# A change to a kernel

A Trainium2 kernel in raw Bass for eight cores. Each change is traced through the code before it is run; then its result is given, and at the end why.

## The inputs

From the reference program:

~~~python
kernel_name = 'mk_sandwich_d1_jaxref_2048_acc702'
def setup_inputs(seed: int = 0):
    np.random.seed(seed)
    _w = jnp.asarray
    def _L0_attn_setup():
        import jax, jax.numpy as jnp
        import numpy as np
        B, L, C, K = (4, 1024, 32, 64)
        key = jax.random.key(seed)
        k1, k2, k3, k4, k5 = jax.random.split(key, 5)
        scale = 1.0 / np.sqrt(K)
        return {'x': jax.random.normal(k1, (B, L, C * K), dtype=jnp.float32), 'Wqkv': jax.random.normal(k2, (C, K, 3 * K), dtype=jnp.float32) * scale, 'bqkv': jax.random.normal(k3, (C, 3 * K), dtype=jnp.float32) * 0.02, 'Wout': jax.random.normal(k4, (K, K), dtype=jnp.float32) * scale, 'bout': jax.random.normal(k5, (K,), dtype=jnp.float32) * 0.02}
    _L0_attn_in = _L0_attn_setup()
    def _L0_ffn_setup():
        import jax, jax.numpy as jnp
        import numpy as np
        DIM_IN = 2048
        DIM_HIDDEN = 8192
        key = jax.random.key(seed)
        k_x, k_g, k_u, k_d = jax.random.split(key, 4)
        s_in = 1.0 / np.sqrt(DIM_IN)
        s_hid = 1.0 / np.sqrt(DIM_HIDDEN)
        x = jax.random.normal(k_x, (4, 2048, DIM_IN), dtype=jnp.float32)
        w_gate = jax.random.uniform(k_g, (DIM_HIDDEN, DIM_IN), jnp.float32, -s_in, s_in)
        w_up = jax.random.uniform(k_u, (DIM_HIDDEN, DIM_IN), jnp.float32, -s_in, s_in)
        w_down = jax.random.uniform(k_d, (DIM_IN, DIM_HIDDEN), jnp.float32, -s_hid, s_hid)
        return {'x': x, 'w_gate': w_gate, 'w_up': w_up, 'w_down': w_down}
    _L0_ffn_in = _L0_ffn_setup()
    _d = {
        "L0_attn_x": _L0_attn_in["x"],
        "L0_attn_Wqkv": _L0_attn_in["Wqkv"],
        "L0_attn_bqkv": _L0_attn_in["bqkv"],
        "L0_attn_Wout": _L0_attn_in["Wout"],
        "L0_attn_bout": _L0_attn_in["bout"],
        "L0_ffn_w_gate": _L0_ffn_in["w_gate"],
        "L0_ffn_w_up": _L0_ffn_in["w_up"],
        "L0_ffn_w_down": _L0_ffn_in["w_down"],
    }
    _x0 = _d["L0_attn_x"]
    _d["L0_attn_x"] = jax.random.normal(jax.random.fold_in(jax.random.key(seed), 1), (4, 4096, 2048), dtype=_x0.dtype)
    del _x0
    return _d
~~~

## The kernel

This version passes the check below.

~~~python
import numpy as np
import concourse.bass as bass
import concourse.mybir as mybir
from concourse.bass_utils import run_bass_kernel_spmd
F32 = mybir.dt.float32
BF16 = mybir.dt.bfloat16
AF = mybir.ActivationFunctionType
ALU = mybir.AluOpType
NCORES = 8
D = 2048
HID = 8192
TOK = 2048
TS = 64
NS = TOK // TS
STEPS = 8
NG = NS * STEPS
W = 512
SPW = W // TS
NW = TOK // W
NHT = HID // 128
NFT = D // 128
NDT = D // 128
EPS = 1e-5
INV = 1.0 / D
G0 = 70
GRP = 192
GU = 2 * NHT
WSLOTS = GRP // 3
FIRST = -2 * STEPS
END = G0 + NW * WSLOTS + 7
RING = 5
CAST_SEMS = 8
LNK = {3: 2, 2: 4, 1: 6}
G1 = G0 - 1
G2 = (G1 + 3) // 4 * 4
def window_slot(g):
    if g < G0 or g >= G0 + NW * WSLOTS:
        return None, None
    return (g - G0) // WSLOTS, (g - G0) % WSLOTS
def groups_of(g):
    w, m = window_slot(g)
    return [] if w is None else [(p, w, 3 * m + p) for p in range(3)]
def weighed_in(g):
    return g + 2 if g < G1 else g + 1
def context_in(g):
    return g + 3 if g < G1 else g + 2
def steps_in(slot_of, g):
    return [n for n in (g - 3, g - 2, g - 1) if 0 <= n < NG and slot_of(n) == g]
def es_buffer(g):
    return g % 4 if g < G2 else (g - G2) % 3
def es_users():
    prev = {}
    held = {}
    for g in range(NG):
        prev[g] = held.get(es_buffer(g))
        held[es_buffer(g)] = g
    return prev
def ln_subchunk(ln, s):
    c = s + 2 if ln == 1 else s - 1
    return c if 0 <= c < NS else None
def stat_uses():
    n = {}
    for g in range(FIRST, END):
        s, k = divmod(g, STEPS)
        for ln in (3, 2, 1):
            c = ln_subchunk(ln, s)
            if k == LNK[ln] and c is not None:
                n[ln, c] = len(n)
    return n
def pool_order():
    out = []
    nxt = 4
    for n in range(GRP):
        while nxt < NS and n >= (26 + 9.5 * (nxt - 4) if nxt <= 10 else 83 + 15 * (nxt - 10)):
            out.append(("x", nxt))
            nxt += 1
        out.append(("w", n))
    return out + [("x", s) for s in range(nxt, NS)]
def build_program():
    nc = bass.Bass("TRN2", target_bir_lowering=False)
    xH = nc.dram_tensor("xH", [NS * 128, NFT * TS], F32, kind="ExternalInput").ap()
    wgT = nc.dram_tensor("wgH", [HID, D], F32, kind="ExternalInput").ap()
    wuT = nc.dram_tensor("wuH", [HID, D], F32, kind="ExternalInput").ap()
    wdT = nc.dram_tensor("wdH", [HID, D], F32, kind="ExternalInput").ap()
    wqkv_d = nc.dram_tensor("wqkv", [128, 48 * 128], F32, kind="ExternalInput").ap()
    wout_d = nc.dram_tensor("wout4", [128, 128], F32, kind="ExternalInput").ap()
    bias_d = nc.dram_tensor("bias8", [8, 1024], F32, kind="ExternalInput").ap()
    ind_d = nc.dram_tensor("ind", [24, W], F32, kind="ExternalInput").ap()
    ident_d = nc.dram_tensor("ident", [128, 128], F32, kind="ExternalInput").ap()
    bo_d = nc.dram_tensor("bo", [128, 1], F32, kind="ExternalInput").ap()
    wc = nc.dram_tensor("wc", [GRP * 128, D], BF16, kind="Internal").ap()
    x2w = nc.dram_tensor("x2w", [NS * 128, NFT * TS], BF16, kind="Internal").ap()
    yT = nc.dram_tensor("yT", [D, TOK], F32, kind="ExternalOutput").ap()
    x2v = x2w.rearrange("(s p) c -> p s c", p=128)
    yTv = yT.rearrange("(f p) tok -> p f tok", p=128)
    A_ = nc.alloc_sbuf_tensor
    wqkv_sb = A_("wqkv_sb", [128, 48 * 128], BF16)
    wout_sb = A_("wout_sb", [128, 128], BF16)
    ones_sb = A_("ones_sb", [128, 128], BF16)
    ident_sb = A_("ident_sb", [128, 128], BF16)
    ind_sb = A_("ind_sb", [24, W], BF16)
    brow_sb = A_("brow_sb", [24, 1024], BF16)
    bo_sb = A_("bo_sb", [128, 1], F32)
    cst_sb = A_("cst_sb", [128, 2], F32)
    nc.const_aps.register(F32, EPS, cst_sb.ap()[:, 0:1])
    nc.const_aps.register(F32, 1.0, cst_sb.ap()[:, 1:2])
    w_sb = [A_(f"w_sb{i}", [128, 16 * 128], BF16) for i in range(RING)]
    xs_sb = A_("xs_sb", [128, 6 * NFT * TS], BF16)
    xn1_sb = [A_(f"xn1_sb{i}", [128, NFT * TS], BF16) for i in range(2)]
    kd_sb = [A_(f"kd_sb{i}", [128, 32 * TS], BF16) for i in range(2)]
    q_sb = [A_(f"q_sb{i}", [128, 16 * TS], BF16) for i in range(2)]
    v_sb = [A_(f"v_sb{i}", [128, 16 * TS], BF16) for i in range(2)]
    es_sb = [A_(f"es_sb{i}", [128, 2 * 32 * TS], BF16) for i in range(3)]
    zs_sb = A_("zs_sb", [128, 2 * 16 * TS], BF16)
    zf_sb = [A_(f"zf_sb{i}", [128, 2 * TS], BF16) for i in range(2)]
    rz_sb = [A_(f"rz_sb{i}", [128, 2 * TS], BF16) for i in range(2)]
    u_sb = A_("u_sb", [128, 2 * TS], BF16)
    msq_sb = A_("msq_sb", [128, TS], F32)
    var_sb = A_("var_sb", [128, TS], F32)
    a_sb = A_("a_sb", [128, TS], BF16)
    b_sb = A_("b_sb", [128, TS], BF16)
    xn2_sb = [A_(f"xn2_sb{i}", [128, NFT * W], BF16) for i in range(2)]
    gated_sb = A_("gated_sb", [128, NHT * W], BF16)
    e1_sb = A_("e1_sb", [128, W], F32)
    m_sb = [A_(f"m_sb{i}", [128, W], BF16) for i in range(2)]
    sq4_sb = A_("sq4_sb", [128, W], BF16)
    mean4_sb = A_("mean4_sb", [128, W], F32)
    var4_sb = A_("var4_sb", [128, W], F32)
    a4_sb = A_("a4_sb", [128, W], BF16)
    b4_sb = A_("b4_sb", [128, W], BF16)
    P_ = nc.alloc_psum_tensor
    fps = [P_(f"fps{i}", [128, W], F32) for i in range(4)]
    cps = [P_(f"cps{i}", [128, W], F32) for i in range(2)]
    qps = P_("qps", [128, W], F32)
    sps = P_("sps", [128, W], F32)
    xs = xs_sb.ap().rearrange("p (r f t) -> p r f t", r=6, f=NFT)
    gated = gated_sb.ap()
    x2r = gated[:, 16 * W:32 * W]
    x2rv = x2r.rearrange("p (s f t) -> p f s t", s=SPW, f=NFT)
    stage = gated[:, 32 * W:64 * W].bitcast(F32)
    es_bufs = [b.ap() for b in es_sb] + [gated[:, 56 * W:64 * W]]
    def es4(g):
        return es_bufs[es_buffer(g)].rearrange("p (j e t) -> p j e t", j=2, e=32)
    def jt(t):
        return t.rearrange("p (j t) -> p j t", t=TS)
    def over_f(row, n=NFT):
        return row.unsqueeze(1).broadcast_to([128, n, row.shape[-1]])
    sem = {n: nc.alloc_semaphore(n) for n in (
        "wqkv_in", "wout_in", "ind_in", "ident_in", "bias_in", "bo_in", "brow_in", "x2r_in",
        "ffn_mm", "z_mm", "ctx_mm", "qkv_mm", "stat_mm", "y2stat_mm",
        "act_chain", "exp_done", "rz_done", "sig_done", "y2_done", "sq4_done", "qkv_out",
        "ao_done", "sq_done", "msq_done", "rstd_done", "mean4_done", "ex4_done", "rstd4_done",
        "const_done", "brow_done", "dve_chain", "s_done", "z_done", "u_done", "p_done", "pre_done",
        "t1_done", "gated_done", "var_done", "stat_free", "x2_done", "xn2_done", "xn1_done",
        "var4_done", "fin_done")}
    for i in range(4):
        for n in ("x_in", "x2_out", "y_out"):
            sem[f"{n}{i}"] = nc.alloc_semaphore(f"{n}{i}")
    for i in range(RING):
        sem[f"w_in{i}"] = nc.alloc_semaphore(f"w_in{i}")
    for i in range(CAST_SEMS):
        sem[f"cast{i}"] = nc.alloc_semaphore(f"cast{i}")
    use = stat_uses()
    prev_user = es_users()
    def w_source(i):
        if i < GU:
            src = wgT if i % 2 == 0 else wuT
            return src[(i // 2) * 128:(i // 2 + 1) * 128, :]
        dt, qr = divmod(i - GU, 4)
        r0 = (qr * 16 + dt) * 128
        return wdT[r0:r0 + 128, :]
    with nc.Block() as block:
        @block.gpsimd
        def _(p):
            def load_x(s):
                if s >= 4:
                    p.wait_ge(sem[f"x2_out{s % 4}"], 16 * (s // 4))
                    p.wait_ge(sem["xn2_done"], s - 3)
                p.dma_start(out=xs[:, s % 4, :, :], in_=xH[s * 128:(s + 1) * 128, :]
                            ).then_inc(sem[f"x_in{s % 4}"], 16)
            load_x(0)
            p.dma_start(out=wqkv_sb.ap(), in_=wqkv_d).then_inc(sem["wqkv_in"], 16)
            p.dma_start(out=wout_sb.ap(), in_=wout_d).then_inc(sem["wout_in"], 16)
            p.dma_start(out=ident_sb.ap(), in_=ident_d).then_inc(sem["ident_in"], 16)
            p.dma_start(out=ind_sb.ap(), in_=ind_d).then_inc(sem["ind_in"], 16)
            for s in (1, 2, 3):
                load_x(s)
            for kind, n in pool_order():
                if kind == "x":
                    load_x(n)
                    continue
                b = n % CAST_SEMS
                if n >= CAST_SEMS:
                    p.wait_ge(sem[f"cast{b}"], 16 * (n // CAST_SEMS))
                p.dma_start(out=wc[n * 128:(n + 1) * 128, :], in_=w_source(n)
                            ).then_inc(sem[f"cast{b}"], 16)
            for b in range(CAST_SEMS):
                p.wait_ge(sem[f"cast{b}"], 16 * (GRP // CAST_SEMS))
            for b in range(4):
                p.wait_ge(sem[f"x_in{b}"], 16 * (NS // 4))
        @block.sync
        def _(s):
            def load_w(n):
                b = n % RING
                i = n % GRP
                if n >= RING:
                    s.wait_ge(sem["ffn_mm"], n - RING + 1)
                if n < GRP:
                    s.wait_ge(sem[f"cast{i % CAST_SEMS}"], 16 * (i // CAST_SEMS + 1))
                s.dma_start(out=w_sb[b].ap(), in_=wc[i * 128:(i + 1) * 128, :]
                            ).then_inc(sem[f"w_in{b}"], 16)
            def spill(c):
                s.wait_ge(sem["x2_done"], c + 1)
                s.dma_start(out=x2v[:, c, :], in_=xs[:, c % 4, :, :]
                            ).then_inc(sem[f"x2_out{c % 4}"], 16)
            def residual(w):
                for b in range(4):
                    s.wait_ge(sem[f"x2_out{b}"], 16 * 2 * (w + 1))
                s.wait_ge(sem["ffn_mm"], GRP * (w + 1))
                s.dma_start(out=x2r.rearrange("p (s c) -> p s c", s=SPW),
                            in_=x2v[:, SPW * w:SPW * (w + 1), :]).then_inc(sem["x2r_in"], 16)
            def store(w, b):
                s.wait_ge(sem["fin_done"], 4 * w + b + 1)
                s.dma_start(out=yTv[:, 4 * b:4 * b + 4, w * W:(w + 1) * W],
                            in_=stage[:, b * 4 * W:(b + 1) * 4 * W]
                            .rearrange("p (f t) -> p f t", f=4)).then_inc(sem[f"y_out{b}"], 16)
            s.dma_start(out=gated[0:8, 0:2048].bitcast(F32), in_=bias_d).then_inc(sem["bias_in"], 16)
            s.dma_start(out=bo_sb.ap(), in_=bo_d).then_inc(sem["bo_in"], 16)
            s.wait_ge(sem["brow_done"], 1)
            for part in range(3):
                s.dma_start(out=brow_sb.ap()[8 * part:8 * part + 8, :],
                            in_=gated[0:8, (4 + part) * 1024:(5 + part) * 1024]
                            ).then_inc(sem["brow_in"], 16)
            for g in range(0, END + 6):
                c, k = divmod(g - 13, STEPS)
                if k == 0 and 0 <= c < NS:
                    spill(c)
                w, m = divmod(g - G0, WSLOTS)
                if 1 <= w <= NW and 5 <= m <= 8:
                    store(w - 1, m - 5)
                for _, ww, i in groups_of(g + 2):
                    n = GRP * ww + i
                    load_w(n)
                    if ww >= 1 and i == RING - 1:
                        residual(ww - 1)
                if g == G0 + NW * WSLOTS:
                    residual(NW - 1)
            s.wait_ge(sem["bo_in"], 16)
            s.wait_ge(sem["brow_in"], 48)
            s.wait_ge(sem["x2r_in"], 16 * NW)
            for b in range(RING):
                s.wait_ge(sem[f"w_in{b}"], 16 * len(range(b, GRP * NW, RING)))
            for b in range(4):
                s.wait_ge(sem[f"x2_out{b}"], 16 * (NS // 4))
                s.wait_ge(sem[f"y_out{b}"], 16 * NW)
        @block.tensor
        def _(t):
            def gate_up(w, i):
                n = GRP * w + i
                h = i // 2
                t.wait_ge(sem[f"w_in{n % RING}"], 16 * (n // RING + 1))
                if i == 0:
                    t.wait_ge(sem["xn2_done"], SPW * (w + 1))
                if i >= 4:
                    t.wait_ge(sem["t1_done" if i % 2 == 0 else "gated_done"], w * NHT + h - 1)
                elif w and i < 2:
                    t.wait_ge(sem["y2_done"], NDT * w - 1 + i)
                elif w:
                    t.wait_ge(sem["mean4_done" if i == 2 else "ex4_done"], w)
                elif i >= 2:
                    t.wait_ge(sem["rz_done"], G1)
                for ft in range(NFT):
                    mm = t.matmul(out=fps[(i + 2) % 4].ap(),
                                  lhsT=w_sb[n % RING].ap()[:, ft * 128:(ft + 1) * 128],
                                  rhs=xn2_sb[w % 2].ap()[:, ft * W:(ft + 1) * W],
                                  start=(ft == 0), stop=(ft == NFT - 1))
                mm.then_inc(sem["ffn_mm"], 1)
            def down(w, i):
                n = GRP * w + i
                dt, qr = divmod(i - GU, 4)
                t.wait_ge(sem[f"w_in{n % RING}"], 16 * (n // RING + 1))
                if dt == 0:
                    t.wait_ge(sem["gated_done"], w * NHT + 16 * (qr + 1))
                if qr == 0 and dt == 0:
                    t.wait_ge(sem["t1_done"], w * NHT + NHT - 1)
                elif qr == 0 and dt == 1:
                    t.wait_ge(sem["gated_done"], w * NHT + NHT - 1)
                elif qr == 0:
                    t.wait_ge(sem["y2_done"], w * NDT + dt - 1)
                for sh in range(16):
                    h = 16 * qr + sh
                    mm = t.matmul(out=fps[2 + dt % 2].ap(),
                                  lhsT=w_sb[n % RING].ap()[:, sh * 128:(sh + 1) * 128],
                                  rhs=gated[:, h * W:(h + 1) * W],
                                  start=(h == 0), stop=(h == NHT - 1))
                mm.then_inc(sem["ffn_mm"], 1)
            def y2_stats(w, dt):
                n = w * NDT + dt
                if dt == 0:
                    t.wait_ge(sem["t1_done"], (w + 1) * NHT)
                    t.wait_ge(sem["gated_done"], (w + 1) * NHT)
                t.wait_ge(sem["y2_done"], n + 1)
                t.matmul(out=fps[0].ap(), lhsT=ones_sb.ap(),
                         rhs=xn2_sb[w % 2].ap()[:, dt * W:(dt + 1) * W],
                         start=(dt == 0), stop=(dt == NDT - 1), skip_group_check=True)
                t.wait_ge(sem["sq4_done"], n + 1)
                t.matmul(out=fps[1].ap(), lhsT=ones_sb.ap(), rhs=sq4_sb.ap(),
                         start=(dt == 0), stop=(dt == NDT - 1), skip_group_check=True
                         ).then_inc(sem["y2stat_mm"], 1)
            def ffn(w, i):
                if i < GU:
                    gate_up(w, i)
                else:
                    down(w, i)
                if i == 0 and w:
                    y2_stats(w - 1, NDT - 1)
                if i >= GU + 5 and (i - GU - 5) % 4 == 0:
                    y2_stats(w, (i - GU - 5) // 4)
            def context(g):
                c, k = divmod(g, STEPS)
                if g == 0:
                    t.wait_ge(sem["wout_in"], 16)
                if k == 0 and c:
                    t.wait_ge(sem["ao_done"], c)
                if g < G1:
                    t.wait_ge(sem["p_done"], g + 1)
                else:
                    t.wait_ge(sem["pre_done"], g - G1 + 1)
                halves = (0, 1) if g < G1 else (0,)
                for b in (0, 1):
                    for j in halves:
                        for par in (0, 1):
                            mm = t.matmul(
                                out=jt(cps[b].ap()[64 * par:64 * par + 64, :]),
                                lhsT=wout_sb.ap()[:, 64 * par:64 * par + 64],
                                rhs=es4(g)[:, j, 16 * b + par:16 * b + 16:2, :],
                                start=(k == 0 and j == 0),
                                stop=(k == STEPS - 1 and j == halves[-1]),
                                tile_position=(0, 64 * par), skip_group_check=True)
                mm.then_inc(sem["ctx_mm"], 1)
            def sum_z(g):
                if g == 0:
                    t.wait_ge(sem["ident_in"], 16)
                if g >= 2:
                    t.wait_ge(sem["rz_done"], g - 1)
                t.wait_ge(sem["exp_done"], g + 1)
                for e in range(32):
                    mm = t.matmul(out=jt(fps[g % 2].ap()[:, 0:2 * TS]), lhsT=ident_sb.ap(),
                                  rhs=es4(g)[:, :, e, :], start=(e == 0), stop=(e == 31))
                mm.then_inc(sem["z_mm"], 1)
            def qkv(c, k):
                n = 8 * c + k
                if n == 0:
                    t.wait_ge(sem["wqkv_in"], 16)
                    t.wait_ge(sem["ind_in"], 16)
                    t.wait_ge(sem["brow_in"], 48)
                if k == 0:
                    t.wait_ge(sem["xn1_done"], c + 1)
                if n:
                    t.wait_ge(sem["qkv_out"], n)
                x = jt(xn1_sb[c % 2].ap())
                t.matmul(out=qps.ap(), lhsT=brow_sb.ap()[:, k * 128:(k + 1) * 128], rhs=ind_sb.ap(),
                         start=True, stop=False, skip_group_check=True)
                for i in range(8):
                    out = qps.ap()[:, i * TS:(i + 1) * TS]
                    if k < 4:
                        cp, r0 = 8 * (k // 2) + i, 64 * (k % 2)
                        mm = t.matmul(out=out,
                                      lhsT=wqkv_sb.ap()[r0:r0 + 64, cp * 128:(cp + 1) * 128],
                                      rhs=x[r0:r0 + 64, cp, :], start=False, stop=(i == 7),
                                      tile_position=(r0, 0), skip_group_check=True)
                    else:
                        j = 8 * (k - 4) + i
                        mm = t.matmul(out=out, lhsT=wqkv_sb.ap()[:, (16 + j) * 128:(17 + j) * 128],
                                      rhs=x[:, j % 16, :], start=False, stop=(i == 7),
                                      skip_group_check=True)
                mm.then_inc(sem["qkv_mm"], 1)
            def stats(ln, c):
                n = use[ln, c]
                r = 4 if ln == 3 else c % 4
                if n:
                    t.wait_ge(sem["stat_free"], n)
                t.wait_ge(sem["sq_done"], n + 1)
                for ft in range(NFT):
                    mm = t.matmul(out=sps.ap()[:, 0:2 * TS].rearrange("p (a t) -> p a t", a=2),
                                  lhsT=ones_sb.ap(), rhs=xs[:, r:6:5 - r, ft, :],
                                  start=(ft == 0), stop=(ft == NFT - 1))
                mm.then_inc(sem["stat_mm"], 1)
            t.wait_ge(sem["const_done"], 1)
            for g in range(FIRST, END):
                s, k = divmod(g, STEPS)
                for p, w, i in groups_of(g):
                    if p == 0:
                        ffn(w, i)
                for n in steps_in(context_in, g):
                    context(n)
                if 0 <= g - 1 < G1:
                    sum_z(g - 1)
                if 0 <= s + 1 < NS:
                    qkv(s + 1, k)
                for p, w, i in groups_of(g):
                    if p == 1:
                        ffn(w, i)
                for ln in (3, 2, 1):
                    c = ln_subchunk(ln, s)
                    if k == LNK[ln] and c is not None:
                        stats(ln, c)
                for p, w, i in groups_of(g):
                    if p == 2:
                        ffn(w, i)
                if g == G0 + NW * WSLOTS:
                    y2_stats(NW - 1, NDT - 1)
        @block.scalar
        def _(a):
            chain = [0]
            def act(**kw):
                a.activation(**kw).then_inc(sem["act_chain"], 1)
                chain[0] += 1
                a.wait_ge(sem["act_chain"], chain[0])
            def silu(w, i):
                n = w * NHT + i // 2
                e1 = e1_sb.ap()
                a.wait_ge(sem["ffn_mm"], GRP * w + i + 1)
                if n:
                    a.wait_ge(sem["sig_done"], n)
                act(out=e1, in_=fps[(i + 2) % 4].ap(), func=AF.Exp, scale=-1.0)
                act(out=e1, in_=e1, func=AF.Ln, bias=1.0)
                if n >= 2:
                    a.wait_ge(sem["gated_done"], n - 1)
                a.activation(out=m_sb[n % 2].ap(), in_=e1, func=AF.Exp, scale=-1.0
                             ).then_inc(sem["sig_done"], 1)
            def y2_out(w, dt):
                n = w * NDT + dt
                y = xn2_sb[w % 2].ap()[:, dt * W:(dt + 1) * W]
                a.wait_ge(sem["ffn_mm"], GRP * w + GU + 4 * dt + 4)
                a.activation(out=y, in_=fps[2 + dt % 2].ap(), func=AF.Copy
                             ).then_inc(sem["y2_done"], 1)
                a.wait_ge(sem["y2_done"], n + 1)
                if n:
                    a.wait_ge(sem["y2stat_mm"], n)
                a.activation(out=sq4_sb.ap(), in_=y, func=AF.Square).then_inc(sem["sq4_done"], 1)
            def ffn(w, i):
                if i < GU:
                    if i % 2 == 0:
                        silu(w, i)
                elif (i - GU) % 4 == 3:
                    y2_out(w, (i - GU) // 4)
            def moments4(w):
                a.wait_ge(sem["y2stat_mm"], NDT * (w + 1))
                if w:
                    a.wait_ge(sem["fin_done"], 4 * w)
                a.activation(out=mean4_sb.ap(), in_=fps[0].ap(), func=AF.Copy, scale=INV
                             ).then_inc(sem["mean4_done"], 1)
                a.activation(out=var4_sb.ap(), in_=fps[1].ap(), func=AF.Copy, scale=INV
                             ).then_inc(sem["ex4_done"], 1)
            def rstd4(w):
                a.wait_ge(sem["var4_done"], w + 1)
                act(out=var4_sb.ap(), in_=var4_sb.ap(), func=AF.Ln, bias=EPS)
                a.activation(out=a4_sb.ap(), in_=var4_sb.ap(), func=AF.Exp, scale=-0.5
                             ).then_inc(sem["rstd4_done"], 1)
            def mean_sq(ln, c):
                n = use[ln, c]
                a.wait_ge(sem["stat_mm"], n + 1)
                a.activation(out=msq_sb.ap(), in_=sps.ap()[:, 0:TS], func=AF.Square, scale=INV
                             ).then_inc(sem["msq_done"], 1)
            def rstd(ln, c):
                n = use[ln, c]
                a.wait_ge(sem["var_done"], n + 1)
                act(out=var_sb.ap(), in_=var_sb.ap(), func=AF.Ln, bias=EPS)
                a.activation(out=a_sb.ap(), in_=var_sb.ap(), func=AF.Exp, scale=-0.5
                             ).then_inc(sem["rstd_done"], 1)
            def squares(ln, c):
                n = use[ln, c]
                r = 4 if ln == 3 else c % 4
                if ln == 1:
                    a.wait_ge(sem[f"x_in{r}"], 16 * (c // 4 + 1))
                elif ln == 2:
                    a.wait_ge(sem["x2_done"], c + 1)
                else:
                    a.wait_ge(sem["ao_done"], c + 1)
                if n:
                    a.wait_ge(sem["stat_mm"], n)
                a.activation(out=xs[:, 5, :, :], in_=xs[:, r, :, :], func=AF.Square
                             ).then_inc(sem["sq_done"], 1)
            def attn_out(c):
                a.wait_ge(sem["ctx_mm"], STEPS * (c + 1))
                if c == 0:
                    a.wait_ge(sem["bo_in"], 16)
                else:
                    a.wait_ge(sem["x2_done"], c)
                a.activation(out=xs[:, 4, 0:8, :], in_=jt(cps[0].ap()), func=AF.Identity,
                             bias=bo_sb.ap()[:, 0:1])
                a.activation(out=xs[:, 4, 8:16, :], in_=jt(cps[1].ap()), func=AF.Identity,
                             bias=bo_sb.ap()[:, 0:1]).then_inc(sem["ao_done"], 1)
            def qkv_out(c, k):
                a.wait_ge(sem["qkv_mm"], 8 * c + k + 1)
                if k < 4:
                    dst = jt(kd_sb[c % 2].ap())[:, 16 * (k // 2) + k % 2:16 * (k // 2) + 16:2, :]
                elif k < 6:
                    dst = jt(q_sb[c % 2].ap()[:, (k - 4) * W:(k - 3) * W])
                else:
                    dst = jt(v_sb[c % 2].ap()[:, (k - 6) * W:(k - 5) * W])
                if c >= 2:
                    a.wait_ge(sem["u_done" if k >= 6 else "s_done"], STEPS * (c - 1))
                a.activation(out=dst, in_=jt(qps.ap()), func=AF.Copy).then_inc(sem["qkv_out"], 1)
            def inv_z(g):
                rz = rz_sb[g % 2].ap()
                if g < G1:
                    a.wait_ge(sem["z_mm"], g + 1)
                    z = fps[g % 2].ap()[:, 0:2 * TS]
                else:
                    a.wait_ge(sem["z_done"], g - G1 + 1)
                    z = zf_sb[g % 2].ap()
                if g >= 2:
                    a.wait_ge(sem["u_done"], g - 1)
                act(out=rz, in_=z, func=AF.Ln)
                a.activation(out=rz, in_=rz, func=AF.Exp, scale=-1.0).then_inc(sem["rz_done"], 1)
            def exp(g):
                es = es_bufs[es_buffer(g)]
                a.wait_ge(sem["s_done"], g + 1)
                a.activation(out=es, in_=es, func=AF.Exp, scale=0.125).then_inc(sem["exp_done"], 1)
            a.wait_ge(sem["const_done"], 2)
            for g in range(FIRST, END):
                s, k = divmod(g, STEPS)
                w, m = divmod(g - G0, WSLOTS)
                for p, ww, i in groups_of(g - 1):
                    if p == 2:
                        ffn(ww, i)
                for ln in (2, 1):
                    c = ln_subchunk(ln, s)
                    if k == LNK[ln] and c is not None:
                        squares(ln, c)
                for ln in (3, 2, 1):
                    c = ln_subchunk(ln, s)
                    if k == LNK[ln] + 1 and c is not None:
                        mean_sq(ln, c)
                if G1 <= g - 1 < NG:
                    inv_z(g - 1)
                if 0 <= g < NG:
                    exp(g)
                if 0 <= g - 1 < G1:
                    inv_z(g - 1)
                for ln in (3, 2, 1):
                    c = ln_subchunk(ln, s)
                    if k == LNK[ln] + 1 and c is not None:
                        rstd(ln, c)
                if 1 <= w <= NW and m == 0:
                    moments4(w - 1)
                if 1 <= w <= NW and m == 1:
                    rstd4(w - 1)
                c = ln_subchunk(3, s)
                if k == 1 and c is not None:
                    attn_out(c)
                    squares(3, c)
                for p, ww, i in groups_of(g):
                    if p < 2:
                        ffn(ww, i)
                if 0 <= s + 1 < NS:
                    qkv_out(s + 1, k)
        @block.vector
        def _(v):
            chain = [0]
            def link(op):
                op.then_inc(sem["dve_chain"], 1)
                chain[0] += 1
            def linked():
                v.wait_ge(sem["dve_chain"], chain[0])
            def scores(g):
                c, k = divmod(g, STEPS)
                if k == 0:
                    v.wait_ge(sem["qkv_out"], 8 * c + 6)
                if prev_user[g] is not None:
                    v.wait_ge(sem["ctx_mm"], prev_user[g] + 1)
                q = jt(q_sb[c % 2].ap())[:, 2 * k:2 * k + 2, :]
                kd = jt(kd_sb[c % 2].ap())
                v.tensor_tensor(out=es4(g), in0=q.unsqueeze(2).broadcast_to([128, 2, 32, TS]),
                                in1=kd.unsqueeze(1).broadcast_to([128, 2, 32, TS]), op=ALU.mult
                                ).then_inc(sem["s_done"], 1)
            def sum_z(g):
                es = es4(g)
                zs = zs_sb.ap().rearrange("p (j e t) -> p j e t", j=2, e=16)
                v.wait_ge(sem["exp_done"], g + 1)
                link(v.tensor_add(out=zs, in0=es[:, :, 0:16, :], in1=es[:, :, 16:32, :]))
                for n in (8, 4, 2):
                    linked()
                    link(v.tensor_add(out=zs[:, :, 0:n, :], in0=zs[:, :, 0:n, :],
                                      in1=zs[:, :, n:2 * n, :]))
                linked()
                v.wait_ge(sem["rz_done"], g - 1)
                v.tensor_add(out=jt(zf_sb[g % 2].ap()), in0=zs[:, :, 0, :], in1=zs[:, :, 1, :]
                             ).then_inc(sem["z_done"], 1)
            def weigh(g):
                c, k = divmod(g, STEPS)
                es = es4(g)
                if k == 0:
                    v.wait_ge(sem["qkv_out"], 8 * c + 8)
                if g:
                    v.wait_ge(sem["p_done"], g)
                v.wait_ge(sem["rz_done"], g + 1)
                v.tensor_mul(out=u_sb.ap(), in0=v_sb[c % 2].ap()[:, 2 * k * TS:(2 * k + 2) * TS],
                             in1=rz_sb[g % 2].ap()).then_inc(sem["u_done"], 1)
                v.wait_ge(sem["u_done"], g + 1)
                u = jt(u_sb.ap()).unsqueeze(2).broadcast_to([128, 2, 32, TS])
                v.tensor_tensor(out=es, in0=es, in1=u, op=ALU.mult).then_inc(sem["p_done"], 1)
                if g < G1:
                    return
                v.wait_ge(sem["p_done"], g + 1)
                v.tensor_add(out=es[:, 0, :, :], in0=es[:, 0, :, :], in1=es[:, 1, :, :]
                             ).then_inc(sem["pre_done"], 1)
            def gate_half(w, i):
                n = w * NHT + i // 2
                m = m_sb[n % 2].ap()
                v.wait_ge(sem["sig_done"], n + 1)
                v.tensor_mul(out=m, in0=m, in1=fps[(i + 2) % 4].ap()).then_inc(sem["t1_done"], 1)
            def up_half(w, i):
                h = i // 2
                n = w * NHT + h
                v.wait_ge(sem["t1_done"], n + 1)
                v.wait_ge(sem["ffn_mm"], GRP * w + i + 1)
                if w and h >= 32:
                    v.wait_ge(sem[f"y_out{(h - 32) // 8}"], 16 * w)
                if w == 0 and h < 16:
                    v.wait_ge(sem["brow_in"], 48)
                v.tensor_mul(out=gated[:, h * W:(h + 1) * W], in0=m_sb[n % 2].ap(),
                             in1=fps[(i + 2) % 4].ap()).then_inc(sem["gated_done"], 1)
            def variance(ln, c):
                n = use[ln, c]
                v.wait_ge(sem["msq_done"], n + 1)
                v.scalar_tensor_tensor(out=var_sb.ap(), in0=sps.ap()[:, TS:2 * TS], scalar=INV,
                                       in1=msq_sb.ap(), op0=ALU.mult, op1=ALU.subtract
                                       ).then_inc(sem["var_done"], 1)
            def shift(ln, c):
                n = use[ln, c]
                v.wait_ge(sem["rstd_done"], n + 1)
                v.scalar_tensor_tensor(out=b_sb.ap(), in0=sps.ap()[:, 0:TS], scalar=INV,
                                       in1=a_sb.ap(), op0=ALU.mult, op1=ALU.mult
                                       ).then_inc(sem["stat_free"], 1)
            def normalise(ln, c):
                n = use[ln, c]
                shift(ln, c)
                x = xs[:, c % 4, :, :]
                if ln == 3:
                    src = dst = xs[:, 4, :, :]
                elif ln == 2:
                    src = x
                    o = (c % SPW) * TS
                    dst = xn2_sb[c // SPW % 2].ap().rearrange("p (f t) -> p f t", f=NFT
                                                              )[:, :, o:o + TS]
                else:
                    src = x
                    dst = jt(xn1_sb[c % 2].ap())
                    if c >= 2:
                        v.wait_ge(sem["qkv_mm"], 8 * (c - 1))
                link(v.tensor_tensor(out=dst, in0=src, in1=over_f(a_sb.ap()), op=ALU.mult))
                v.wait_ge(sem["stat_free"], n + 1)
                linked()
                op = v.tensor_tensor(out=dst, in0=dst, in1=over_f(b_sb.ap()), op=ALU.subtract)
                if ln == 3:
                    link(op)
                    linked()
                    v.tensor_add(out=x, in0=x, in1=dst).then_inc(sem["x2_done"], 1)
                elif ln == 2:
                    op.then_inc(sem["xn2_done"], 1)
                else:
                    op.then_inc(sem["xn1_done"], 1)
            def variance4(w):
                t = e4
                v.wait_ge(sem["mean4_done"], w + 1)
                link(v.tensor_mul(out=t, in0=mean4_sb.ap(), in1=mean4_sb.ap()))
                v.wait_ge(sem["ex4_done"], w + 1)
                linked()
                v.tensor_sub(out=var4_sb.ap(), in0=var4_sb.ap(), in1=t
                             ).then_inc(sem["var4_done"], 1)
            def finish(w, b):
                y = xn2_sb[w % 2].ap()[:, b * 4 * W:(b + 1) * 4 * W]
                y3 = y.rearrange("p (f t) -> p f t", f=4)
                if b == 0:
                    v.wait_ge(sem["rstd4_done"], w + 1)
                    link(v.tensor_mul(out=b4_sb.ap(), in0=mean4_sb.ap(), in1=a4_sb.ap()))
                link(v.tensor_tensor(out=y3, in0=y3, in1=over_f(a4_sb.ap(), 4), op=ALU.mult))
                linked()
                link(v.tensor_tensor(out=y3, in0=y3, in1=over_f(b4_sb.ap(), 4), op=ALU.subtract))
                linked()
                v.wait_ge(sem["x2r_in"], 16 * (w + 1))
                v.tensor_tensor(
                    out=stage[:, b * 4 * W:(b + 1) * 4 * W]
                    .rearrange("p (f s t) -> p f s t", f=4, s=SPW),
                    in0=y.rearrange("p (f s t) -> p f s t", f=4, s=SPW),
                    in1=x2rv[:, 4 * b:4 * b + 4, :, :], op=ALU.add).then_inc(sem["fin_done"], 1)
            e4 = stage[:, 0:W]
            v.memset(ones_sb.ap(), 1.0).then_inc(sem["const_done"], 1)
            v.memset(cst_sb.ap()[:, 0:1], EPS)
            v.memset(cst_sb.ap()[:, 1:2], 1.0).then_inc(sem["const_done"], 1)
            b8 = gated[0:8, 0:2048].bitcast(F32)
            rest = gated[0:8, 2048:4096].bitcast(F32)
            part = [gated[0:8, (4 + i) * 1024:(5 + i) * 1024] for i in range(3)]
            v.wait_ge(sem["bias_in"], 16)
            link(v.tensor_copy(out=part[0], in_=b8))
            linked()
            link(v.tensor_sub(out=rest, in0=b8, in1=part[0]))
            linked()
            link(v.tensor_copy(out=part[1], in_=rest))
            linked()
            link(v.tensor_sub(out=rest, in0=rest, in1=part[1]))
            linked()
            v.tensor_copy(out=part[2], in_=rest).then_inc(sem["brow_done"], 1)
            for g in range(FIRST, END):
                s, k = divmod(g, STEPS)
                w, m = divmod(g - G0, WSLOTS)
                if G1 <= g - 1 < NG:
                    sum_z(g - 1)
                if 0 <= g < NG:
                    scores(g)
                for ln in (3, 2, 1):
                    c = ln_subchunk(ln, s)
                    if k == LNK[ln] + 1 and c is not None:
                        variance(ln, c)
                if 1 <= w <= NW and m == 1:
                    variance4(w - 1)
                for p, ww, i in groups_of(g - 1):
                    if i < GU and i % 2 == 1 and p >= 1:
                        up_half(ww, i)
                    elif i < GU and i % 2 == 0 and p == 2:
                        gate_half(ww, i)
                for n in steps_in(weighed_in, g):
                    weigh(n)
                for p, ww, i in groups_of(g):
                    if i < GU and i % 2 == 1 and p == 0:
                        up_half(ww, i)
                    elif i < GU and i % 2 == 0 and p < 2:
                        gate_half(ww, i)
                for ln in (3, 2, 1):
                    c = ln_subchunk(ln, s)
                    if k == LNK[ln] + 1 and c is not None:
                        normalise(ln, c)
                if 1 <= w <= NW and 2 <= m <= 5:
                    finish(w - 1, m - 2)
    return nc
_PROG = [None]
def _host_inputs(L0_attn_x, L0_attn_Wqkv, L0_attn_bqkv, L0_attn_Wout,
                 L0_attn_bout, L0_ffn_w_gate, L0_ffn_w_up, L0_ffn_w_down):
    xt = np.asarray(L0_attn_x, dtype=np.float32).reshape(-1, D)
    wgH = np.ascontiguousarray(
        np.asarray(L0_ffn_w_gate, np.float32).reshape(64, 128, 16, 128)
        .transpose(0, 3, 2, 1).reshape(HID, D))
    wuH = np.ascontiguousarray(
        np.asarray(L0_ffn_w_up, np.float32).reshape(64, 128, 16, 128)
        .transpose(0, 3, 2, 1).reshape(HID, D))
    wdH = np.ascontiguousarray(
        np.asarray(L0_ffn_w_down, np.float32).reshape(16, 128, 4, 16, 128)
        .transpose(2, 0, 4, 3, 1).reshape(HID, D))
    Wq = np.asarray(L0_attn_Wqkv, np.float32)
    qw = Wq[:, :, 0:64]
    kw = Wq[:, :, 64:128]
    vw = Wq[:, :, 128:192]
    kblk = np.zeros((128, 16, 128), np.float32)
    qblk = np.zeros((128, 16, 128), np.float32)
    vblk = np.zeros((128, 16, 128), np.float32)
    for cp in range(16):
        for par in (0, 1):
            r = slice(64 * par, 64 * par + 64)
            c = 2 * cp + par
            kblk[r, cp, 0:64] = kw[c]
            kblk[r, cp, 64:128] = kw[c]
            qblk[r, cp, r] = qw[c]
            vblk[r, cp, r] = vw[c]
    wqkv = np.ascontiguousarray(np.concatenate([kblk, qblk, vblk], axis=1).reshape(128, 48 * 128))
    Wo = np.asarray(L0_attn_Wout, np.float32)
    w2 = np.concatenate([Wo, Wo], axis=0)
    wout4 = np.ascontiguousarray(np.concatenate([w2, w2], axis=1))
    b3 = np.asarray(L0_attn_bqkv, np.float32).reshape(32, 3, 64)
    kb = np.concatenate([b3[:, 1, :]] * 2, axis=1).reshape(2, 8, 2, 128)
    kb = kb.transpose(0, 2, 1, 3).reshape(4, 8, 128)
    qb = b3[:, 0, :].reshape(2, 8, 128)
    vb = b3[:, 2, :].reshape(2, 8, 128)
    bias8 = np.ascontiguousarray(
        np.concatenate([kb, qb, vb], axis=0).transpose(1, 0, 2).reshape(8, 1024))
    ind = np.ascontiguousarray(
        np.concatenate([np.repeat(np.eye(8, dtype=np.float32), TS, axis=1)] * 3, axis=0))
    ident = np.eye(128, dtype=np.float32)
    bo = np.ascontiguousarray(
        np.concatenate([np.asarray(L0_attn_bout, np.float32)] * 2)[:, None])
    in_maps = []
    for i in range(NCORES):
        xs = xt[i * TOK:(i + 1) * TOK]
        xHc = np.ascontiguousarray(
            xs.reshape(NS, TS, NFT, 128).transpose(0, 3, 2, 1).reshape(NS * 128, NFT * TS))
        in_maps.append({
            "xH": xHc,
            "wgH": wgH, "wuH": wuH, "wdH": wdH,
            "wqkv": wqkv, "wout4": wout4, "bias8": bias8, "ind": ind, "ident": ident, "bo": bo,
        })
    return in_maps
def kernel(L0_attn_x, L0_attn_Wqkv, L0_attn_bqkv, L0_attn_Wout, L0_attn_bout,
           L0_ffn_w_gate, L0_ffn_w_up, L0_ffn_w_down):
    in_maps = _host_inputs(L0_attn_x, L0_attn_Wqkv, L0_attn_bqkv, L0_attn_Wout,
                           L0_attn_bout, L0_ffn_w_gate, L0_ffn_w_up,
                           L0_ffn_w_down)
    if _PROG[0] is None:
        _PROG[0] = build_program()
    res = run_bass_kernel_spmd(_PROG[0], in_maps, core_ids=list(range(NCORES)))
    parts = [np.asarray(r["yT"]).T for r in res.results]
    out = np.concatenate(parts, axis=0).reshape(4, 4096, D)
    return np.ascontiguousarray(out, dtype=np.float32)
~~~

## The check

Each version is built for the chip and then run in the instruction-level simulator with its race detector on. The run must end, and the outputs must be finite and agree with the reference within bounds. A version can fail by a data race, a semaphore race, a deadlock, NaN or inf, wrong values, a read of memory that it has not written, or a refusal by the build. The simulator fills memory that was never written with NaN and refuses most reads of bytes that still belong to an earlier tile.

## Change 1, to the kernel above

~~~diff
--- before.py
+++ after.py
@@ -26,6 +26,7 @@
 GRP = 192
 GU = 2 * NHT
 WSLOTS = GRP // 3
+GU_SLOTS = 39
 FIRST = -2 * STEPS
 END = G0 + NW * WSLOTS + 7
 RING = 5
@@ -37,9 +38,13 @@
     if g < G0 or g >= G0 + NW * WSLOTS:
         return None, None
     return (g - G0) // WSLOTS, (g - G0) % WSLOTS
+def first_group(m):
+    if m <= GU_SLOTS:
+        return m * GU // GU_SLOTS
+    return GU + (m - GU_SLOTS) * (GRP - GU) // (WSLOTS - GU_SLOTS)
 def groups_of(g):
     w, m = window_slot(g)
-    return [] if w is None else [(p, w, 3 * m + p) for p in range(3)]
+    return [] if w is None else [(i - first_group(m), w, i) for i in range(first_group(m), first_group(m + 1))]
 def weighed_in(g):
     return g + 2 if g < G1 else g + 1
 def context_in(g):
@@ -406,7 +411,7 @@
                     if k == LNK[ln] and c is not None:
                         stats(ln, c)
                 for p, w, i in groups_of(g):
-                    if p == 2:
+                    if p >= 2:
                         ffn(w, i)
                 if g == G0 + NW * WSLOTS:
                     y2_stats(NW - 1, NDT - 1)
@@ -524,7 +529,7 @@
                 s, k = divmod(g, STEPS)
                 w, m = divmod(g - G0, WSLOTS)
                 for p, ww, i in groups_of(g - 1):
-                    if p == 2:
+                    if p >= 2:
                         ffn(ww, i)
                 for ln in (2, 1):
                     c = ln_subchunk(ln, s)
@@ -720,7 +725,7 @@
                 for p, ww, i in groups_of(g - 1):
                     if i < GU and i % 2 == 1 and p >= 1:
                         up_half(ww, i)
-                    elif i < GU and i % 2 == 0 and p == 2:
+                    elif i < GU and i % 2 == 0 and p >= 2:
                         gate_half(ww, i)
                 for n in steps_in(weighed_in, g):
                     weigh(n)
~~~

### Trace

1. Hunks in order.
 - `GU_SLOTS = 39` is a new constant.
 - `first_group(m)` maps a window slot to its first weight group. `groups_of` now yields `(i - first_group(m), w, i)`. Together these move every group's slot, hence the use times of `w_sb`, `fps`, `gated` and `m_sb`, and of `ffn_mm`, `t1_done`, `gated_done` and `sig_done`.
 - The tensor loop's last place becomes `p >= 2`.
 - The scalar loop's delayed place becomes `p >= 2`.
 - The vector loop's delayed even place becomes `p >= 2`.

2. Coverage of groups. `GU` = 128 and `WSLOTS` = 64. `first_group` gives 0, 3, 6, 9, 13 for m = 0..4, so slot 3 holds 9..12, which is four groups. `first_group(38)` = 4864//39 = 124 and `first_group(39)` = 128, so slot 38 holds 124..127. Slot 39 holds 128 and 129 (64//25 = 2). Slot 40 holds 130..132. Slot 63 starts at 128 + 1536//25 = 189, and `first_group(64)` = 192. Gate/up slots have 3 or 4 groups and down slots 2 or 3. Nothing is skipped or repeated, and p runs 0..3.

3. Is every p placed once on each engine? Tensor: p 0, p 1, p >= 2. Scalar: `p < 2` in its own slot, `p >= 2` in the next. Vector: odd p 0 and even p < 2 in its own slot; odd `p >= 1` and even `p >= 2` in the next. All are covered. `t1_done` and `gated_done` are counts, so order matters. An even start F runs gate(F), then in the next slot up(F+1), gate(F+2), up(F+3). An odd start runs up(F), gate(F+1), then up(F+2), gate(F+3). Both are ascending.

4. PSUM reuse. `gate_up` writes `fps[(i + 2) % 4]` after `t1_done` or `gated_done` reaches `w * NHT + h - 1`, which means group i-4 has been consumed. That wait names groups rather than slots, so re-spacing cannot make a bank conflict. At the change to down, bank 2 was last used by i=124, gate index 62, covered by `t1_done >= 63`. Bank 3 was last used by 125, covered by `gated_done >= 63` at i=132. Banks 0 and 1 for `y2_stats` wait for both counts at 64.

5. Can the fourth group deadlock? At p 3 of slot g, the tensor engine needs i-4, the last group of slot g-1. The vector engine handles that in the first part of iteration g, after `sum_z(g-1)`, `scores(g)` and `variance`. `scores(g)` needs `ctx_mm` from at most tensor iteration g-1; `variance` needs `stat_mm` from g-1 through the scalar `mean_sq`. Neither needs the tail of tensor iteration g. For p 1 after a four-group even slot, F+5 needs up(F+1), also in the first part of iteration g. No cycle forms.

6. Scalar side. `silu` waits `gated_done >= n - 1`, that is, up group i-3. For p 0 after a four-group even slot, i-3 is p 1 of slot g-1, now consumed in vector iteration g rather than g-1. Vector work before it needs `msq_done`, `exp_done`, `rz_done`, `qkv_out` and `ctx_mm`. Scalar iteration g issues `mean_sq`, `inv_z`, `exp` and `rstd` before that `ffn`, and `rstd` needs only `var_done`, which precedes `up_half`. For p 3 after an odd start, i-3 is p 0 of the same slot, handled in vector iteration g-1. Both close.

7. Down slots of two groups. `y2_out` belongs to i0 = 131 + 4dt, and `y2_stats(dt)` follows group i0+2. If i0+2 is p 0, i0 is p 0 of a two-group slot or p 1 of a three-group slot, so it is evacuated in scalar iteration g-1. If i0 is p 2, i0+2 is p 1 of the next slot, and the scalar engine runs that `y2_out` first in that iteration. This matters at `k == 1`, where `attn_out` waits for contexts the tensor engine issues after p 0; in neither case does p 0 need scalar work beyond that wait. `i == 0` needs `y2_out(15)`, group 191, p 2 of slot 63, which runs at the start of the scalar iteration ahead of `attn_out`.

8. i=131, in slot 40, waits for `gated_done` 64, i.e. up group 127. That is p 3 of slot 38 and is handled early in vector iteration 39. Closed.

9. Weight ring. `load_w(n)` waits `ffn_mm >= n - RING + 1`. For the last load of a four-group slot g+2, n-5 is the second-to-last group of slot g+1, and the engines reach it without a later sync item. `residual` still fires at i=4, in slot 1 (groups 3..5) as before, and waits for `ffn_mm >= GRP * (w + 1)`.

10. Earlier casts. Could sync block on a cast that sits behind an x load whose spill is further down the sync queue? `load_x(s)` needs `spill(s-4)`, at sync iteration 8(s-4)+13, so the first cast after it must belong to slot 8(s-4)+15 or later. s=10: n=83, m=25, g=95 against 63. s=13: n=128, g=109 against 87. s=14: n=143, about g=114 against 95. s=17: n=188, g=132 against 119. From s=18 on, x loads follow all casts. `xn2_done`, at vector iteration 8(s-4)+13, clears equally. The margin shrank but remains.

11. Aliases in `gated`. `x2r` is blocks 16..31. Group 33 now lies in slot 10 (32..35), p 1, so its `up_half` is in vector iteration 11, after `finish` at m 2..5 on the same engine; it waits for the `t1_done` of group 32, whose `gate_half` is issued after those reads. Blocks from 32 up start at group 65, slot 20, and `up_half` carries the `y_out` wait. `es_bufs[3]` is last used by step 71, whose context is at 73; block 56 is written about slot 34 (g=104), after later `scores` waits on `ctx_mm`. The next window's block 0 waits for that window's own `ffn_mm`, past all down reads.

12. `xn2_sb`. Group 0 still falls in slot 0, with `xn2_done >= SPW * (w + 1)`; chunk 8w+7 is normalised at g = 64w+69, one iteration earlier. `y2_out` overwrites only after all gate/up groups, through `ffn_mm`. New chunks reach a reused buffer at slot 7, after `finish` at slots 2..5.

13. Forecast. No fault was found. The riskiest change is the fourth group per slot reusing an `fps` bank, closed by `t.wait_ge(sem["t1_done" if i % 2 == 0 else "gated_done"], w * NHT + h - 1)`, whose producers come early enough. The next risk, casts needed sooner, keeps at least 13 slots in the cases computed. The arithmetic is unchanged, so a pass is expected.

Verdict before the run: it passes the check (chance of passing: 91 in 100).

### Result

The version passed the check. It also gave the right result on a Trainium2 chip.

## Why change 1 passed

A near version deadlocked:

~~~text
DeadlockException: Deadlock detected!
simulate(): machine quiescent with 5 timeline(s) still parked — deadlock:
  Core 0: DVE waits for an instruction of its own.
  Core 0: DVE is stuck at I-30435 (EventSemaphore, just before kernel.py:629): t1_done (Sem136) is 6 and must be >= 7. DVE I-30440 (TensorTensor, kernel.py:619) would add 1, but comes 5 instructions after this wait, on the same engine; 229 more instructions would add to it.
[cut]
~~~

From that version to this one:

~~~diff
--- before.py
+++ after.py
@@ -412,5 +412,5 @@
                         stats(ln, c)
                 for p, w, i in groups_of(g):
-                    if p == 2:
+                    if p >= 2:
                         ffn(w, i)
                 if g == G0 + NW * WSLOTS:
@@ -530,5 +530,5 @@
                 w, m = divmod(g - G0, WSLOTS)
                 for p, ww, i in groups_of(g - 1):
-                    if p == 2:
+                    if p >= 2:
                         ffn(ww, i)
                 for ln in (2, 1):
@@ -726,5 +726,5 @@
                     if i < GU and i % 2 == 1 and p >= 1:
                         up_half(ww, i)
-                    elif i < GU and i % 2 == 0 and p == 2:
+                    elif i < GU and i % 2 == 0 and p >= 2:
                         gate_half(ww, i)
                 for n in steps_in(weighed_in, g):
~~~

What decides it is a rule of the code: each weight group must be run exactly once on each engine, because the waits are running counts. The new `groups_of` makes some slots four groups long, so p reaches 3. Slot 3 holds groups 9 to 12, and group 12, an even gate group, is p 3. The `p >= 2` tests in the tensor, scalar and vector loops give it a place.

The near version tested `p == 2` there. No engine then ran group 12: no matmul, no `silu`, no `gate_half`. The next slot starts at group 13, whose `up_half` (h = 6) waits for `t1_done` 7 while groups 0, 2, 4, 6, 8 and 10 had given 6. The message reads "t1_done (Sem136) is 6 and must be >= 7", with the next increment behind the wait on the same engine; by the printed order that is likely the gate of group 14. Five four-group slots per window start odd (9, 45, 55, 91, 101), so 20 of 256 gates were lost: 6 + 1 + 229 = 236, as reported.

The kernel before the change used `3 * m + p` with p at most 2, which made `p == 2` complete. Bank reuse stays safe because `gate_up` waits by group index rather than by slot.

The trace in hindsight. Step 3 decided it: it placed every p, including 3, once on each engine and kept the gate and up counts ascending. Step 2 supplied the ranges. Step 1 is false where it says that every group's slot moves: groups 0 to 11 and 189 to 191, among others, keep theirs.

Step 10 has one false number: "n=143, about g=114". `first_group(45)` is 128 + 384//25 = 143, so slot 45 and g = 115; the conclusion stands. Step 7 leaves out the case where i0 + 2 is p 2; there i0 is p 0 of the same slot, and the tensor engine issues the contexts before that place. It also leaves out i0 at p 1 of a two-group slot, with i0 + 2 at p 1 of the next; there the scalar engine runs `y2_out` one iteration earlier.

The passing run settles for the simulator the doubts on `silu`, the casts and the aliases in `gated`; the separate chip run gave the right result.

To carry over. When a schedule change lets a slot hold more items than before, check that the position tests on every engine still cover each position exactly once, since counted waits can stall when an item is dropped, as here, where the next increment comes behind the wait on the same engine.
